# A change to a kernel

A Trainium2 kernel in Tile for eight cores. Each change is traced through the code before it is run; then its result is given, and at the end why.

## The inputs

From the reference program:

~~~python
kernel_name = 'mk_hybrid_d1_jaxref_r8_6f90a3'
~~~

The reference program's inputs, by name, type and shape, before any split over the cores:

~~~text
L0_attn_a_x: bfloat16 [4, 1024, 128]
L0_attn_a_w_attn: bfloat16 [256, 128]
L0_attn_a_b_attn: bfloat16 [256]
L0_attn_a_w_k2: bfloat16 [128, 128]
L0_attn_a_b_k2: bfloat16 [128]
L0_attn_a_w_proj: bfloat16 [128, 128]
L0_attn_a_b_proj: bfloat16 [128]
L0_attn_b_W_in: bfloat16 [128, 512]
L0_attn_b_conv_w: bfloat16 [256, 1, 4]
L0_attn_b_conv_b: bfloat16 [256]
L0_attn_b_W_x: bfloat16 [256, 96]
L0_attn_b_W_dt: bfloat16 [64, 256]
L0_attn_b_b_dt: bfloat16 [256]
L0_attn_b_A_log: bfloat16 [256, 16]
L0_attn_b_D: bfloat16 [256]
L0_attn_b_W_out: bfloat16 [256, 128]
L0_ffn_sw1: bfloat16 [128, 256]
L0_ffn_sw2: bfloat16 [128, 256]
L0_ffn_sw3: bfloat16 [256, 128]
L0_ffn_ew1: bfloat16 [8, 128, 256]
L0_ffn_ew2: bfloat16 [8, 128, 256]
L0_ffn_ew3: bfloat16 [8, 256, 128]
L0_ffn_rw: bfloat16 [128, 8]
L0_ffn_rb: bfloat16 [8]
~~~

## The kernel

This version passes the check below. Parts that the changes do not touch are left out, as marked.

~~~python
import contextlib
import numpy as np
from concourse import mybir, bass
from concourse.libnrt import PhysicalAddress
from concourse.kernels.custom_comms.operand import DstId, remote_transfer
from concourse.kernels.custom_comms.subchip_allgather import plan
A = mybir.ActivationFunctionType
O = mybir.AluOpType
BF, HF, F32, U32 = mybir.dt.bfloat16, mybir.dt.float16, mybir.dt.float32, mybir.dt.uint32
T, D = 1024, 128
LS = [256, 512, 256]
NCH = len(LS)
ST = [sum(LS[:c]) for c in range(NCH)]
SC = 8.0 ** -0.5
def input_shard_spec():
    return {
        "L0_attn_a_x": (("core_a", "core_b"), None, None),
        "L0_attn_a_w_k2": ("hbm", None),
        "L0_attn_a_b_k2": ("hbm",),
        "L0_attn_b_W_dt": (None, "hbm"),
        "L0_attn_b_b_dt": ("hbm",),
        "L0_attn_b_A_log": ("hbm", None),
        "L0_attn_b_D": ("hbm",),
    }
class K:
    pass
def kernel(tc, ins, outs):
    nc = tc.nc
    V, S, G, PE = nc.vector, nc.scalar, nc.gpsimd, nc.tensor
    i_ = lambda n: ins["L0_" + n]
    k = K()
    with contextlib.ExitStack() as st:
        P = st.enter_context(tc.sbuf_pool(name="sb", bufs=1))
        PS = st.enter_context(tc.psum_pool(name="ps", bufs=1))
        DR = st.enter_context(tc.tile_pool(name="dr", bufs=1, space=bass.MemoryType.DRAM))
        def sb(name, shape, dt=HF, bufs=1):
            return P.tile(shape, dt, tag=name, name=name, bufs=bufs)
        def pt_(tag, bufs, shape=None, dt=F32):
            return PS.tile(shape or [128, 512], dt, tag=tag, name=tag, bufs=bufs)
        def sc():
            return pt_("sc", 2, [128, 2, 512])
        def pv():
            return pt_("pv", 1)
        def ab(dt=F32):
            return pt_("ab", 2, [128, 512] if dt == F32 else [128, 1024], dt)
        def acc():
            return pt_("acc", 1)
        def exp_table():
            if k.table != "exp":
                S.preload_act_table_set("natural_log_exp_and_others")
                k.table = "exp"
        def silu_table():
            if k.table != "silu":
                S.preload_act_table_set("silu_and_others")
                k.table = "silu"
        k.table = "exp0"
# ... lines 57 to 63 left out
        def send(slot, src_of, dst_of):
            for arm in tc.SwitchCoreId([mybir.EngineType.Pool], n=128):
                me = plan(2, 0)[arm.pa.phys]
                tr = []
                for d, w in enumerate(me.writes):
                    pa = PhysicalAddress.from_phys(w.dst)
                    tr.append(remote_transfer(
                        dst_ids=[DstId(rid=pa.rid, pnc=pa.pnc)], dma_engine_mask=w.engines,
                        remote_sem=cc.sems[slot].sem, src=src_of(d), dst=dst_of(me.rank)))
                cc.remote_dma_fused(tr)
# ... lines 74 to 77 left out
        ra = pida % 2
        S.preload_act_table_set("exp_and_others")
        ii = np.arange(128)
        table = np.zeros((128, 402), np.float32)
        table[:, 0:128] = np.eye(128)
        blk = (ii[:, None] // 32 == ii[None] // 32) & (ii[:, None] % 32 < 8) & (ii[None] % 32 < 8)
        table[:, 128:256] = blk
        table[:, 256:384] = ii[:, None] < ii[None]
        table[:, 384:392] = np.arange(8)[None]
        table[8::32, 392] = 1.0
        table[:, 393] = 1e-5
        table[0:64, 394:402] = ii[:64, None] // 8 == ii[None, :8]
        tabh = np.zeros((128, 128 + 256), np.float16)
        tabh[:, 0:128] = np.eye(128)
        for f in range(64):
            tabh[f, 128 + (f // 32) * 128 + 32 * ((f // 8) % 4) + f % 8] = 1.0
        vs = np.zeros((256, 64), np.float16)
        for c in range(2):
            for f in range(64):
                vs[c * 128 + 64 * c + f, f] = 1.0
        pat = np.zeros((2, 2048), np.float16)
        pat[0, 8::32] = 1.0
        tabd = nc.inline_tensor(table, name="tabd")
        tabhd = nc.inline_tensor(tabh, name="tabhd")
        vsd = nc.inline_tensor(vs, name="vsd")
        patd = nc.inline_tensor(pat, name="patd")
        xt = sb("xt", [128, 8, D], BF)
        xv = i_("attn_a_x")[0, :, :].rearrange("(n p) d -> p n d", p=128)
        nc.sync.dma_start(out=xt[:, 0:2, :], in_=xv[:, 0:2, :])
        th = sb("th", [128, 384])
        nc.scalar.dma_start(out=th[:], in_=tabhd[:, :])
        wnat = sb("wnat", [64, 3, D], BF)
        wa = i_("attn_a_w_attn")
        nc.sync.dma_start(out=wnat[:, 0, :], in_=wa[bass.ds(r * 64, 64), :])
        nc.sync.dma_start(out=wnat[:, 1, :], in_=wa[bass.ds(r * 64 + 128, 64), :])
        nc.scalar.dma_start(out=wnat[:, 2, :], in_=i_("attn_a_w_k2")[:, :])
        bnat = sb("bnat", [64, 3], BF)
        ba = i_("attn_a_b_attn").rearrange("(a b) -> a b", b=1)
        nc.sync.dma_start(out=bnat[:, 0:1], in_=ba[bass.ds(r * 64, 64), :])
        nc.sync.dma_start(out=bnat[:, 1:2], in_=ba[bass.ds(r * 64 + 128, 64), :])
        nc.scalar.dma_start(out=bnat[:, 2:3], in_=i_("attn_a_b_k2").rearrange("(a b) -> a b", b=1)[:, :])
        nc.sync.dma_start(out=xt[:, 2:6, :], in_=xv[:, 2:6, :])
        vsel = sb("vsel", [128, 64])
        nc.scalar.dma_start(out=vsel[:], in_=vsd[bass.ds(ra * 128, 128), :])
        vaug = sb("vaug", [128, 8, 8, 32])
        yar = sb("yar", [128, 8, 8, 32])
        eau = sb("eau", [128, 8, 8, 32])
        nc.scalar.dma_start(out=vaug[:].rearrange("p a b c -> p (a b c)"), in_=patd[0:1, :].to_broadcast([128, 2048]))
        tab = sb("tab", [128, 402], F32)
        nc.sync.dma_start(out=tab[:], in_=tabd[:, :])
        nc.sync.dma_start(out=xt[:, 6:8, :], in_=xv[:, 6:8, :])
        nc.scalar.dma_start(out=yar[:].rearrange("p a b c -> p (a b c)"), in_=patd[1:2, :].to_broadcast([128, 2048]))
        nc.scalar.dma_start(out=eau[:].rearrange("p a b c -> p (a b c)"), in_=patd[1:2, :].to_broadcast([128, 2048]))
        xo = [sb(f"xo{c}", [128, LS[c] // 256, D], BF) for c in range(NCH)]
        for c in range(NCH):
            nc.sync.dma_start(out=xo[c][:], in_=i_("attn_a_x")[0, bass.ds(r * (LS[c] // 2) + ST[c], LS[c] // 2), :].rearrange("(n p) d -> p n d", p=128))
        wpn = sb("wpn", [128, D], BF)
        nc.sync.dma_start(out=wpn[:], in_=i_("attn_a_w_proj")[:, :])
        bpr = sb("bpr", [1, D], BF)
        nc.sync.dma_start(out=bpr[:], in_=i_("attn_a_b_proj").rearrange("(a b) -> a b", a=1)[:, :])
# ... lines 138 to 169 left out
        nc.sync.dma_start(out=winz[:], in_=win[:, bass.ds(r * 128 + 256, 128)])
        nc.sync.dma_start(out=wdt[:], in_=i_("attn_b_W_dt")[:, :])
        nc.sync.dma_start(out=bdt[:], in_=i_("attn_b_b_dt").rearrange("(a b) -> a b", a=1)[:, :])
        nc.sync.dma_start(out=alog[:], in_=i_("attn_b_A_log")[:, :])
        nc.sync.dma_start(out=dcol[:], in_=i_("attn_b_D").rearrange("(a b) -> a b", b=1)[:, :])
        nc.sync.dma_start(out=wo[:], in_=i_("attn_b_W_out")[:, :].rearrange("(a p) d -> p a d", p=128))
        idf = tab[:, 0:128]
        blockm = tab[:, 128:256]
        strict = tab[:, 256:384]
        iota8 = tab[:, 384:392]
        row8 = tab[:, 392:393]
        epsc = tab[:, 393:394]
        headsel = tab[0:64, 394:402]
        idh = th[:, 0:128]
        sel = th[0:64, 128:384]
        idb = sb("idb", [128, 128], BF)
        ones = sb("ones", [1, 512])
        G.memset(ones[:], 1.0)
        nhalf = sb("nhalf", [128, 8], F32)
        G.memset(nhalf[:], -0.5)
        def rstd(mv, ve, n, act):
            if act:
                exp_table()
                S.activation(ve[:, 0:n], mv[:, 0:n, 1], A.Ln, bias=epsc)
                S.activation(ve[:, 0:n], ve[:, 0:n], A.Exp, scale=-0.5)
            else:
                V.tensor_scalar(ve[:, 0:n], mv[:, 0:n, 1], 1e-5, None, op0=O.add)
                G.tensor_tensor(ve[:, 0:n], ve[:, 0:n], nhalf[:, 0:n], op=O.pow)
        def layernorm(xin, n, xout, act=True):
            stt = sb("stt", [128, 8, 6], F32, 3)
            mv = sb("mv", [128, 8, 2], F32, 3)
            ve = sb("ve", [128, 8], F32, 3)
            for t in range(n):
                V.bn_stats(stt[:, t, :], xin[:, t, :])
            for t in range(n):
                V.bn_aggr(mv[:, t, :], stt[:, t, :])
            rstd(mv, ve, n, act)
            for t in range(n):
                V.tensor_scalar(xout[:, t, :], xin[:, t, :], mv[:, t, 0:1], ve[:, t:t + 1], op0=O.subtract, op1=O.mult)
        V.tensor_copy(idb[:], idh)
        wpad = sb("wpad", [128, 3, 256], BF)
        selb = sb("selb", [64, 256], BF)
        V.tensor_copy(selb[:], sel)
        ps = sc()
        for m in range(3):
            PE.matmul(ps[:, m // 2, (m % 2) * 256:(m % 2) * 256 + 256], lhsT=wnat[:, m, :], rhs=selb[:], start=True, stop=True)
        S.copy(wpad[:, 0:2, :].rearrange("p a b -> p (a b)"), ps[:, 0, :])
        S.copy(wpad[:, 2, :], ps[:, 1, 0:256])
        bcol = sb("bcol", [128, 2, 3], F32)
        bt = sb("bt", [128, 2], F32)
        def biases():
            ps = ab()
            for g in range(2):
                PE.matmul(ps[:, 3 * g:3 * g + 3], lhsT=selb[:, g * 128:(g + 1) * 128], rhs=bnat[:], start=(g == 0), stop=(g == 1))
            V.tensor_copy(bcol[:], ps[:, 0:6].rearrange("p (g m) -> p g m", g=2))
            V.tensor_scalar(bcol[:, :, 1], bcol[:, :, 1], row8, None, op0=O.add)
            V.tensor_scalar(bt[:], bcol[:, :, 2], 0.01 * SC, None, op0=O.mult)
        def bound():
            sq = sb("sq", [64, 2, D], F32)
            nr_ = sb("nr_", [64, 2], F32)
            ba_ = sb("ba_", [64, 2], F32)
            pr_ = sb("pr_", [64, 1], F32)
            mb = sb("mb", [1, 2], F32)
            fl = sb("fl", [1, 1], mybir.dt.int32)
            V.tensor_tensor(sq[:], wnat[:, 0:2, :], wnat[:, 0:2, :], op=O.mult)
            V.tensor_reduce(nr_[:], sq[:], axis=mybir.AxisListType.X, op=O.add)
            half = sb("half", [64, 2], F32)
            G.memset(half[:], 0.5)
            G.tensor_tensor(nr_[:], nr_[:], half[:], op=O.pow)
            V.scalar_tensor_tensor(ba_[:], bnat[:, 0:2], -1.0, bnat[:, 0:2], op0=O.mult, op1=O.max)
            V.scalar_tensor_tensor(nr_[:], nr_[:], 11.32, ba_[:], op0=O.mult, op1=O.add)
            V.tensor_tensor(pr_[:], nr_[:, 0:1], nr_[:, 1:2], op=O.mult)
            ps = ab()
            PE.matmul(ps[0:1, 0:8], lhsT=pr_[:], rhs=headsel, start=True, stop=True)
            V.tensor_reduce(mb[:, 0:1], ps[0:1, 0:8], axis=mybir.AxisListType.X, op=O.max)
            V.tensor_scalar(mb[:, 1:2], mb[:, 0:1], 60.0 / SC, None, op0=O.is_gt)
            V.tensor_copy(fl[:], mb[:, 1:2])
            k.flag = nc.values_load(fl[0:1, 0:1], engines=(mybir.EngineType.PE, mybir.EngineType.DVE), min_val=0, max_val=1)
        def true_max(c):
            with tc.If(k.flag > 0):
                nm = sb("nm", [128, 8, 32], HF)
                mrow = sb("mrow", [128, 8], F32)
                V.memset(nm[:], 0.0)
                for t in range(ST[c] // 128, (ST[c] + LS[c]) // 128):
                    ts = slice(t * 128, t * 128 + 128)
                    for h in range(8):
                        g, j = h // 4, h % 4
                        rows = slice(32 * j, 32 * j + 8)
                        ps = sc()
                        pf = ps[:].rearrange("p a b -> p (a b)")
                        for o in range(0, (t + 1) * 128, 512):
                            w = min(512, (t + 1) * 128 - o)
                            PE.matmul(pf[:, o:o + w], lhsT=qT[rows, g, ts], rhs=kT[rows, g, o:o + w], start=True, stop=True, tile_position=(32 * j, 0))
                        V.scalar_tensor_tensor(pf[:, ts], strict, -1e30, pf[:, ts], op0=O.mult, op1=O.add)
                        V.tensor_reduce(mrow[:, h:h + 1], pf[:, 0:(t + 1) * 128], axis=mybir.AxisListType.X, op=O.max)
                    V.tensor_scalar(nm[:, :, 8], mrow[:], -1.0, None, op0=O.mult)
                    pt = ab(HF)
                    for g in range(2):
                        PE.transpose(pt[:, g * 128:(g + 1) * 128], nm[:, 4 * g:4 * g + 4, :].rearrange("p j i -> p (j i)"), idh)
                    V.tensor_tensor(qT[:, :, ts], qT[:, :, ts], pt[:, 0:256].rearrange("p (g t) -> p g t", g=2), op=O.add)
        xn = sb("xn", [128, 8, D])
        xnT = sb("xnT", [128, T + 1])
        qT = sb("qT", [128, 2, T])
        kT = sb("kT", [128, 2, T])
        qaT = sb("qaT", [128, 2, T])
        kaT = sb("kaT", [128, 2, T])
        katok = sb("katok", [128, 8, 256])
        vsh = sb("vsh", [128, 8, 64])
        k.S = None
        def xnorm(lo, hi, act=False):
            n = (hi - lo) // 128
            layernorm(xt[:, lo // 128:hi // 128], n, xn[:, lo // 128:hi // 128], act)
            ps = ab(HF)
            for t in range(n):
                PE.transpose(ps[:, t * 128:(t + 1) * 128], xn[:, lo // 128 + t, :], idh)
            V.tensor_copy(xnT[:, lo:hi], ps[:, 0:hi - lo])
        def qk(lo, hi):
            w = hi - lo
            for g in range(2):
                gs = slice(g * 128, g * 128 + 128)
                p1 = ab()
                PE.matmul(p1[:, 0:w], lhsT=wpad[:, 0, gs], rhs=xnT[:, lo:hi], start=True, stop=True)
                V.tensor_scalar(qT[:, g, lo:hi], p1[:, 0:w], bcol[:, g, 0:1], None, op0=O.add)
                p1 = ab()
                PE.matmul(p1[:, 0:w], lhsT=wpad[:, 1, gs], rhs=xnT[:, lo:hi], start=True, stop=True)
                S.activation(kT[:, g, lo:hi], p1[:, 0:w], A.Identity, bias=bcol[:, g, 1:2])
        def vproj(lo, hi):
            ps = ab()
            a, n = lo // 128, (hi - lo) // 128
            for t in range(n):
                PE.matmul(ps[:, t * 64:(t + 1) * 64], lhsT=xnT[:, lo + t * 128:lo + t * 128 + 128], rhs=vsel[:], start=(t == 0), stop=(t == n - 1))
            V.tensor_copy(vaug[:, a:a + n, :, 0:8], ps[:, 0:n * 64].rearrange("p (t h i) -> p t h i", t=n, h=8))
        def qaka(lo, hi):
            w = hi - lo
            for g in range(2):
                gs = slice(g * 128, g * 128 + 128)
                V.scalar_tensor_tensor(qaT[:, g, lo:hi], qT[:, g, lo:hi], 0.02, qT[:, g, lo:hi], op0=O.mult, op1=O.min)
                p2 = ab()
                PE.matmul(p2[:, 0:w], lhsT=wpad[:, 2, gs], rhs=xnT[:, lo:hi], start=True, stop=True)
                S.activation(kaT[:, g, lo:hi], p2[:, 0:w], A.Tanh, bias=bt[:, g:g + 1], scale=0.01 * SC)
                V.tensor_scalar(kaT[:, g, lo:hi], kaT[:, g, lo:hi], 0.5 * SC, 0.5 * SC, op0=O.mult, op1=O.add)
        def vshift(ts):
            ps = ab()
            for t in ts:
                o = t * 128 + 1
                PE.matmul(ps[:, (t - ts[0]) * 64:(t - ts[0] + 1) * 64], lhsT=xnT[:, o:o + 128], rhs=vsel[:], start=(t == ts[0]), stop=(t == ts[-1]))
            n = len(ts)
            V.tensor_copy(vsh[:, ts[0]:ts[0] + n, :], ps[:, 0:n * 64].rearrange("p (t f) -> p t f", t=n))
        def katoks(lo, hi):
            a, n = lo // 128, (hi - lo) // 128
            for g in range(2):
                ps = ab(HF)
                for t in range(n):
                    PE.transpose(ps[:, t * 128:(t + 1) * 128], kaT[:, g, lo + t * 128:lo + t * 128 + 128], idh)
                V.tensor_copy(katok[:, a:a + n, g * 128:(g + 1) * 128], ps[:, 0:n * 128].rearrange("p (t f) -> p t f", t=n))
        class Attn:
            def __init__(self, c):
                self.c, self.kb0, self.L, self.s0 = c, ST[c] // 128, LS[c], ST[c]
                kb0 = self.kb0
                if LS[c] == 512:
                    packs = [[(kb, 0)] for kb in range(kb0)] + [[(kb0, 0)], [(kb0 + 1, 1), (kb0 + 3, 3)], [(kb0 + 2, 2)]]
                else:
                    packs = [[(kb, 0), (kb + 1, 0)] for kb in range(0, kb0, 2)] + [[(kb0, 0), (kb0 + 1, 1)]]
                self.work = [(g, pk) for g in range(2) for pk in packs]
                self.i = 0
                self.pend = []
                self.y = [None, None]
                self.done = [False, False]
            def score(self):
                c, L, s0 = self.c, self.L, self.s0
                g, pk = self.work[self.i]
                self.i += 1
                off, segs = 0, []
                for kb, dq in pk:
                    segs.append((kb, dq, off, L - 128 * dq))
                    off += L - 128 * dq
                pts = []
                for jp in range(2):
                    s_ = sc()
                    pt = sb("pt", [128, 2, 512], BF, 4)
                    for kb, dq, o, w in segs:
                        for jj in range(2):
                            j = 2 * jp + jj
                            rows = slice(32 * j, 32 * j + 9)
                            PE.matmul(s_[:, jj, o:o + w], lhsT=kT[rows, g, kb * 128:kb * 128 + 128],
                                      rhs=qT[rows, g, s0 + 128 * dq:s0 + L], start=True, stop=True, tile_position=(32 * j, 0))
                    S.activation(pt[:, :, 0:off], s_[:, :, 0:off], A.Exp, scale=SC)
                    for kb, dq, o, w in segs:
                        if kb >= self.kb0:
                            G.affine_select(out=pt[:, :, o:o + 128], in_=pt[:, :, o:o + 128], pattern=[[0, 2], [1, 128]],
                                            compare_op=O.is_ge, fill=0.0, base=0, channel_multiplier=-1)
                    pts.append(pt)
                self.pend.append((g, pts, segs))
            def pvmm(self):
                g, pts, segs = self.pend.pop(0)
                first = self.y[g] is None
                if first:
                    self.y[g] = pv()
                last = self.kb0 + 2 if self.L == 512 else self.kb0 + 1
                for kb, dq, o, w in segs:
                    for j in range(4):
                        PE.matmul(self.y[g][32 * j:32 * j + 32, 128 * dq:self.L], lhsT=vaug[:, kb, 4 * g + j, :], rhs=pts[j // 2][:, j % 2, o:o + w],
                                  start=first, stop=(kb == last), tile_position=(0, 32 * j))
                    first = False
                if segs[-1][0] == last:
                    self.finish(g)
            def step(self, n=1):
                if k.table == "silu":
                    exp_table()
                for _ in range(n):
                    if self.i < len(self.work):
                        self.score()
                        if len(self.pend) > 1:
                            self.pvmm()
                    elif self.pend:
                        self.pvmm()
            def finish(self, g):
# ... lines 387 to 395 left out
                tsl = slice(kb0, kb0 + n)
                V.tensor_tensor(yar[:, tsl, 4 * g:4 * g + 4, 0:8], yt4[:, :, :, 0:8], rec[:, 0:n].unsqueeze(3).to_broadcast([128, n, 4, 8]), op=O.mult)
                V.tensor_tensor(eau[:, tsl, 4 * g:4 * g + 4, 0:8], vsh[:, tsl].rearrange("p t (h i) -> p t h i", h=8)[:, :, 4 * g:4 * g + 4],
                                yar[:, tsl, 4 * g:4 * g + 4, 0:8], op=O.subtract)
        def ma_scores(t0):
            ma = sb("ma", [128, 4, 4, 128], HF, 2)
            for jp in range(2):
                s_ = sc()
                for tt in range(2):
                    ts = slice((t0 + tt) * 128, (t0 + tt) * 128 + 128)
# ... lines 406 to 413 left out
        def ma_out(c, tp, ma, ysend):
            yT = acc()
            LO = LS[c] // 2
# ... lines 417 to 443 left out
        def ma_all(c, mid=None):
            ysend = sb(f"ysend{c}", [128, 2, 2, LS[c] // 2], HF, 1)
            for tp in range(LS[c] // 256):
                ma_out(c, tp, ma_scores(ST[c] // 128 + 2 * tp), ysend)
                if mid:
                    mid()
            send(c, lambda d: ysend[:, d], lambda s: yfull[c][:, s])
        x1, x2, x3 = [[sb(f"x{i}_{c}", [128, LS[c] // 256, D], F32) for c in range(NCH)] for i in (1, 2, 3)]
# ... lines 452 to 455 left out
        def proj(c):
            n = LS[c] // 256
            cc.wait_inc(cc.sems[c], 16, acquire=[yfull[c][:]], expected_ns=2500)
            ps = ab()
            for t in range(n):
                o = ps[:, t * 128:(t + 1) * 128]
                PE.matmul(o, lhsT=ones[:, 0:128], rhs=bprh[:], start=(t == 0), stop=False)
                for s in range(2):
                    for g in range(2):
                        PE.matmul(o, lhsT=yfull[c][:, s, g, t * 128:(t + 1) * 128], rhs=wpp[:, 2 * s + g, :], start=False, stop=(t == n - 1 and s == 1 and g == 1))
            V.tensor_tensor(fl_(x1[c]), ps[:, 0:n * 128], fl_(xo[c]), op=O.add)
        def normT(tiles, name, act):
            n = len(tiles)
            xf = sb("xf", [128, 2, D], HF, 2)
            stt = sb("stt", [128, 8, 6], F32, 3)
            mv = sb("mv", [128, 8, 2], F32, 3)
            ve = sb("ve", [128, 8], F32, 3)
            for t, x_ in enumerate(tiles):
                V.bn_stats(stt[:, t, :], x_)
            for t in range(n):
                V.bn_aggr(mv[:, t, :], stt[:, t, :])
            rstd(mv, ve, n, act)
            for t, x_ in enumerate(tiles):
                V.tensor_scalar(xf[:, t, :], x_, mv[:, t, 0:1], ve[:, t:t + 1], op0=O.subtract, op1=O.mult)
            ps = ab(HF)
            for t in range(n):
                PE.transpose(ps[:, t * 128:(t + 1) * 128], xf[:, t, :], idh)
            xT = sb(name, [128, 256], HF, 2)
            V.tensor_copy(xT[:, 0:n * 128], ps[:, 0:n * 128])
            return xT
        EXP = [8] + list(range(8))
        class FFN:
            def __init__(self, tiles, big=False, act=True):
                self.tiles, self.n, self.N, self.big = tiles, len(tiles), 128 * len(tiles), big
                self.xT = normT([t[0] for t in tiles], "xT", act)
                self.sl = sb("sl", [128, 9, 512], HF, 1)
            def run(self):
                self.a([8])
                self.gates()
                self.a(range(0, 4))
                self.a(range(4, 8))
                self.b()
# ... lines 498 to 522 left out
            def a(self, es):
                silu_table()
                N = self.N
# ... lines 526 to 589 left out
        tl1 = lambda c: [(x1[c][:, t, :], x2[c][:, t, :]) for t in range(LS[c] // 256)]
        tl2 = lambda c: [(x3[c][:, t, :], x4[c][:, t, :]) for t in range(LS[c] // 256)]
        wk = sb("wk", [128, 2, 4, D])
        cbf = sb("cbf", [128, 2], F32)
        na = sb("na", [128, 16], F32)
        dd = sb("dd", [128, 128])
        dcf = sb("dcf", [128, 1], F32)
        k.h = None
        def late_consts():
            wpz = sb("wpz", [128, 4, 4, 32], BF)
            G.memset(wpz[:], 0.0)
            G.tensor_copy(wpz[:, :, :, 0:8], wpn[:].rearrange("p (s j i) -> p s j i", s=4, j=4))
            ps = ab(BF)
            for s in range(4):
                PE.transpose(ps[:, s * 128:(s + 1) * 128], wpz[:, s].rearrange("p j i -> p (j i)"), idb[:])
            V.tensor_copy(wpp[:].rearrange("p s d -> p (s d)"), ps[:, 0:512])
            bpr2 = sb("bpr2", [1, D], F32)
            G.tensor_scalar(bpr2[:], bpr[:], 2.0, None, op0=O.mult)
            G.tensor_copy(bprh[:], bpr2[:])
            G.memset(xm[0][:, 0:4], 0.0)
            S.activation(na[:], alog[:], A.Exp)
            G.tensor_scalar(na[:], na[:], -1.0, None, op0=O.mult)
            for o in range(2):
                for q in range(4):
                    G.tensor_tensor(wk[:, o, q, :], winx[:, o, :], cwb[:, o, :, q], op=O.mult)
            G.tensor_copy(cbf[:], cb[:])
            G.tensor_copy(dcf[:], dcol[:])
            G.tensor_scalar(dd[:], idf, dcf[:, 0:1], None, op0=O.mult)
        def mamba_in(c, act=True):
            LO = LS[c] // 2
            xT = normT([x2[c][:, t, :] for t in range(LO // 128)], "xT2", act)
            send(NCH + c, lambda d: xT[:, 0:LO], lambda s: xm[c][:, 4 + s * LO:4 + (s + 1) * LO])
        class Mamba:
            def __init__(self, c):
                self.c, self.L = c, LS[c]
            def head(self):
                c, L = self.c, self.L
                cc.wait_inc(cc.sems[NCH + c], 16, acquire=[xm[c][:]], expected_ns=2500)
                silu_table()
                xc = self.xc = sb("xc", [128, 2, 512], HF, 2)
# ... lines 630 to 645 left out
                scr = DR.tile([32, L], HF, tag=f"scr{c}", name=f"scr{c}")
# ... lines 647 to 653 left out
            def softplus(self):
                xc, xds, L = self.xc, self.xds, self.L
                dl = ab()
                PE.matmul(dl[:, 0:L], lhsT=bdt[:], rhs=ones[:, 0:L], start=True, stop=False)
                PE.matmul(dl[:, 0:L], lhsT=wdt[:], rhs=xds[0:64, 0:L], start=False, stop=True)
                t1 = sb("t1", [128, 512], F32)
                self.delta = delta = sb("delta", [128, 512], F32, 2)
                exp_table()
                S.activation(t1[:, 0:L], dl[:, 0:L], A.Abs)
                S.activation(t1[:, 0:L], t1[:, 0:L], A.Exp, scale=-1.0)
                S.activation(t1[:, 0:L], t1[:, 0:L], A.Ln, bias=1.0)
                V.scalar_tensor_tensor(delta[:, 0:L], dl[:, 0:L], 0.0, t1[:, 0:L], op0=O.max, op1=O.add)
                self.u = sb("u", [128, 512], HF, 2)
                V.tensor_tensor(self.u[:, 0:L], delta[:, 0:L], xc[:, 0, 0:L], op=O.mult)
                self.hn = sb("hn", [128, 16], HF, 2)
                self.yp, self.hcs = None, []
            def quad(self, q):
                exp_table()
                L, bc = self.L, self.bcs[q]
                dA, bb = [sb(nm, [128, 4, 512], HF, 2) for nm in ("dA", "bb")]
                hc = hs = sb("hs", [128, 4, 512], HF, 4)
                for n in range(4):
                    S.activation(dA[:, n, 0:L], self.delta[:, 0:L], A.Exp, scale=na[:, 4 * q + n:4 * q + n + 1])
                w = 512 // L
                for n in range(0, 4, w):
                    G.tensor_tensor(bb[:, n:n + w, 0:L], bc[:, 0, n:n + w, 0:L], self.u[:, 0:L].unsqueeze(1).to_broadcast([128, w, L]), op=O.mult)
                for n in range(4):
                    V.tensor_tensor_scan(hs[:, n, 0:L], dA[:, n, 0:L], bb[:, n, 0:L], 0.0 if k.h is None else k.h[:, 4 * q + n:4 * q + n + 1], O.mult, O.add)
                V.tensor_copy(self.hn[:, 4 * q:4 * q + 4], hs[:, :, L - 1])
                for n in range(0, 2, w):
                    G.tensor_tensor(hc[:, n:n + w, 0:L], hs[:, n:n + w, 0:L], bc[:, 1, n:n + w, 0:L], op=O.mult)
                V.tensor_tensor(hc[:, 2:4, 0:L], hs[:, 2:4, 0:L], bc[:, 1, 2:4, 0:L], op=O.mult)
                self.hcs.append(hc)
            def ysum(self, q):
                L = self.L
                if self.yp is None:
                    self.yp = acc()
                    PE.matmul(self.yp[:, 0:L], lhsT=dd[:], rhs=self.xc[:, 0, 0:L], start=True, stop=False)
                for n in range(4):
                    PE.matmul(self.yp[:, 0:L], lhsT=idh, rhs=self.hcs[q][:, n, 0:L], start=False, stop=(q == 3 and n == 3))
            def tail(self):
                for q in range(4):
                    self.ysum(q)
                k.h = self.hn
                c, L = self.c, self.L
                ym = sb("ym", [128, 512], HF, 2)
                V.tensor_tensor(ym[:, 0:L], self.yp[:, 0:L], self.zs[:, 0:L], op=O.mult)
                send(2 * NCH + c, lambda d: ym[:, d * (L // 2):(d + 1) * (L // 2)], lambda s: yrec[c][:, s])
        def mamba_out(c):
            n = LS[c] // 256
            cc.wait_inc(cc.sems[2 * NCH + c], 16, acquire=[yrec[c][:]], expected_ns=2500)
            ps = ab()
            for t in range(n):
                for s in range(2):
                    PE.matmul(ps[:, t * 128:(t + 1) * 128], lhsT=yrec[c][:, s, t * 128:(t + 1) * 128], rhs=wo[:, s, :], start=(t == 0 and s == 0), stop=(t == n - 1 and s == 1))
            V.tensor_tensor(fl_(x3[c]), ps[:, 0:n * 128], fl_(x2[c]), op=O.add)
        def bcast(c):
            cc.remote_dma_broadcast_einops(every[c][:], fl_(x4[c]), remote_sem=cc.sems[3 * NCH + c], repeat="R p f -> S p R f")
        def store(c):
            n = LS[c] // 256
            cc.wait_inc(cc.sems[3 * NCH + c], 16, acquire=[every[c][:]], expected_ns=3000)
            ev = every[c][:].rearrange("p (b r) (t d) -> p b r t d", b=4, t=n)
            ov = outs[0][:, ST[c]:ST[c] + LS[c], :].rearrange("b (r t p) d -> p b r t d", r=2, t=n)
            for r_ in range(2):
                for t in range(n):
                    (nc.sync if r_ else nc.scalar).dma_start(out=ov[:, :, r_, t], in_=ev[:, :, r_, t])
        R = [(0, 256), (256, 768), (768, 1024)]
        with tc.manual_schedule(engines={mybir.EngineType.Activation}):
            G.memset(xnT[:, T:T + 1], 0.0)
            xnorm(*R[0])
            biases()
            qk(*R[0])
            vproj(*R[0])
            bound()
            AT = [Attn(c) for c in range(NCH)]
            M = [Mamba(c) for c in range(NCH)]
            true_max(0)
            AT[0].step(1)
            xnorm(*R[1])
            vshift([0, 1])
            qaka(*R[0])
            katoks(*R[0])
            AT[0].step(4)
            qk(*R[1])
            vproj(*R[1])
            late_consts()
            true_max(1)
            AT[1].step(1)
            ma_all(0, lambda: AT[1].step(2))
            qaka(*R[1])
            xnorm(*R[2])
            qk(*R[2])
            vproj(*R[2])
            qaka(*R[2])
            true_max(2)
            with tc.high_priority(offset=300):
                proj(0)
                f = FFN(tl1(0), act=False)
                f.run()
                mamba_in(0, act=False)
            vshift([2, 3, 4, 5, 6, 7])
            katoks(*R[1])
            katoks(*R[2])
            AT[1].step(5)
            with tc.high_priority(offset=300):
                M[0].head()
                M[0].softplus()
            AT[1].step(20)
            M[0].quad(0)
            M[0].quad(1)
            ma_all(1)
            M[0].quad(2)
            M[0].quad(3)
            M[0].tail()
            AT[2].step(2)
            with tc.high_priority(offset=300):
                proj(1)
                f = FFN(tl1(1))
                f.run()
                mamba_in(1)
            AT[2].step(20)
            ma_all(2)
            with tc.high_priority(offset=300):
                M[1].head()
                M[1].softplus()
            M[1].quad(0)
            M[1].quad(1)
            with tc.high_priority(offset=300):
                proj(2)
                mamba_out(0)
                f = FFN(tl1(2) + tl2(0), big=True)
                f.run()
                bcast(0)
                mamba_in(2)
            M[1].quad(2)
            M[1].quad(3)
            M[1].tail()
            M[2].head()
            M[2].softplus()
            store(0)
            M[2].quad(0)
            M[2].quad(1)
            with tc.high_priority(offset=300):
                mamba_out(1)
                f = FFN(tl2(1), big=True)
                f.run()
                bcast(1)
            M[2].quad(2)
            M[2].quad(3)
            M[2].tail()
            store(1)
            mamba_out(2)
            f = FFN(tl2(2), big=True)
            f.run()
            bcast(2)
            store(2)
~~~

## The check

Each version is built for the chip and then run in the instruction-level simulator with its race detector on. The run must end, and the outputs must be finite and agree with the reference within bounds. A version can fail by a data race, a semaphore race, a deadlock, NaN or inf, wrong values, a read of memory that it has not written, or a refusal by the build. The simulator fills memory that was never written with NaN and refuses most reads of bytes that still belong to an earlier tile. Tile gives a tile its slot at its first write; tiles of one tag take their slots in the order in which the code first writes them, while other ready work may be reordered; a deadlock over slots is found when the kernel is built.

## Change 1, to the kernel above

~~~diff
--- before.py
+++ after.py
@@ -78,15 +78,15 @@
         ra = pida % 2
         S.preload_act_table_set("exp_and_others")
         ii = np.arange(128)
-        table = np.zeros((128, 402), np.float32)
+        table = np.zeros((128, 384), np.float32)
+        tsm = np.zeros((128, 18), np.float32)
         table[:, 0:128] = np.eye(128)
         blk = (ii[:, None] // 32 == ii[None] // 32) & (ii[:, None] % 32 < 8) & (ii[None] % 32 < 8)
         table[:, 128:256] = blk
         table[:, 256:384] = ii[:, None] < ii[None]
-        table[:, 384:392] = np.arange(8)[None]
-        table[8::32, 392] = 1.0
-        table[:, 393] = 1e-5
-        table[0:64, 394:402] = ii[:64, None] // 8 == ii[None, :8]
+        tsm[:, 0:8] = np.arange(8)[None]
+        tsm[8::32, 8] = 1.0
+        tsm[0:64, 10:18] = ii[:64, None] // 8 == ii[None, :8]
         tabh = np.zeros((128, 128 + 256), np.float16)
         tabh[:, 0:128] = np.eye(128)
         for f in range(64):
@@ -98,6 +98,7 @@
         pat = np.zeros((2, 2048), np.float16)
         pat[0, 8::32] = 1.0
         tabd = nc.inline_tensor(table, name="tabd")
+        tsmd = nc.inline_tensor(tsm, name="tsmd")
         tabhd = nc.inline_tensor(tabh, name="tabhd")
         vsd = nc.inline_tensor(vs, name="vsd")
         patd = nc.inline_tensor(pat, name="patd")
@@ -107,25 +108,25 @@
         th = sb("th", [128, 384])
         nc.scalar.dma_start(out=th[:], in_=tabhd[:, :])
         wnat = sb("wnat", [64, 3, D], BF)
-        wa = i_("attn_a_w_attn")
-        nc.sync.dma_start(out=wnat[:, 0, :], in_=wa[bass.ds(r * 64, 64), :])
-        nc.sync.dma_start(out=wnat[:, 1, :], in_=wa[bass.ds(r * 64 + 128, 64), :])
+        wa = i_("attn_a_w_attn").rearrange("(m h p) d -> p m h d", m=2, h=2)
         nc.scalar.dma_start(out=wnat[:, 2, :], in_=i_("attn_a_w_k2")[:, :])
+        nc.sync.dma_start(out=wnat[:, 0:2, :].unsqueeze(2), in_=wa[:, :, bass.ds(r, 1), :])
         bnat = sb("bnat", [64, 3], BF)
-        ba = i_("attn_a_b_attn").rearrange("(a b) -> a b", b=1)
-        nc.sync.dma_start(out=bnat[:, 0:1], in_=ba[bass.ds(r * 64, 64), :])
-        nc.sync.dma_start(out=bnat[:, 1:2], in_=ba[bass.ds(r * 64 + 128, 64), :])
+        ba = i_("attn_a_b_attn").rearrange("(m h p) -> p m h", m=2, h=2)
+        nc.sync.dma_start(out=bnat[:, 0:2].unsqueeze(2), in_=ba[:, :, bass.ds(r, 1)])
         nc.scalar.dma_start(out=bnat[:, 2:3], in_=i_("attn_a_b_k2").rearrange("(a b) -> a b", b=1)[:, :])
+        tsmall = sb("tsmall", [128, 18], F32)
+        nc.scalar.dma_start(out=tsmall[:], in_=tsmd[:, :])
         nc.sync.dma_start(out=xt[:, 2:6, :], in_=xv[:, 2:6, :])
         vsel = sb("vsel", [128, 64])
         nc.scalar.dma_start(out=vsel[:], in_=vsd[bass.ds(ra * 128, 128), :])
+        nc.sync.dma_start(out=xt[:, 6:8, :], in_=xv[:, 6:8, :])
         vaug = sb("vaug", [128, 8, 8, 32])
         yar = sb("yar", [128, 8, 8, 32])
         eau = sb("eau", [128, 8, 8, 32])
         nc.scalar.dma_start(out=vaug[:].rearrange("p a b c -> p (a b c)"), in_=patd[0:1, :].to_broadcast([128, 2048]))
-        tab = sb("tab", [128, 402], F32)
+        tab = sb("tab", [128, 384], F32)
         nc.sync.dma_start(out=tab[:], in_=tabd[:, :])
-        nc.sync.dma_start(out=xt[:, 6:8, :], in_=xv[:, 6:8, :])
         nc.scalar.dma_start(out=yar[:].rearrange("p a b c -> p (a b c)"), in_=patd[1:2, :].to_broadcast([128, 2048]))
         nc.scalar.dma_start(out=eau[:].rearrange("p a b c -> p (a b c)"), in_=patd[1:2, :].to_broadcast([128, 2048]))
         xo = [sb(f"xo{c}", [128, LS[c] // 256, D], BF) for c in range(NCH)]
@@ -176,10 +177,9 @@
         idf = tab[:, 0:128]
         blockm = tab[:, 128:256]
         strict = tab[:, 256:384]
-        iota8 = tab[:, 384:392]
-        row8 = tab[:, 392:393]
-        epsc = tab[:, 393:394]
-        headsel = tab[0:64, 394:402]
+        iota8 = tsmall[:, 0:8]
+        row8 = tsmall[:, 8:9]
+        headsel = tsmall[0:64, 10:18]
         idh = th[:, 0:128]
         sel = th[0:64, 128:384]
         idb = sb("idb", [128, 128], BF)
@@ -187,34 +187,18 @@
         G.memset(ones[:], 1.0)
         nhalf = sb("nhalf", [128, 8], F32)
         G.memset(nhalf[:], -0.5)
-        def rstd(mv, ve, n, act):
-            if act:
-                exp_table()
-                S.activation(ve[:, 0:n], mv[:, 0:n, 1], A.Ln, bias=epsc)
-                S.activation(ve[:, 0:n], ve[:, 0:n], A.Exp, scale=-0.5)
-            else:
-                V.tensor_scalar(ve[:, 0:n], mv[:, 0:n, 1], 1e-5, None, op0=O.add)
-                G.tensor_tensor(ve[:, 0:n], ve[:, 0:n], nhalf[:, 0:n], op=O.pow)
-        def layernorm(xin, n, xout, act=True):
-            stt = sb("stt", [128, 8, 6], F32, 3)
-            mv = sb("mv", [128, 8, 2], F32, 3)
-            ve = sb("ve", [128, 8], F32, 3)
-            for t in range(n):
-                V.bn_stats(stt[:, t, :], xin[:, t, :])
-            for t in range(n):
-                V.bn_aggr(mv[:, t, :], stt[:, t, :])
-            rstd(mv, ve, n, act)
-            for t in range(n):
-                V.tensor_scalar(xout[:, t, :], xin[:, t, :], mv[:, t, 0:1], ve[:, t:t + 1], op0=O.subtract, op1=O.mult)
-        V.tensor_copy(idb[:], idh)
+        def rstd(mv, ve, n):
+            V.tensor_scalar(ve[:, 0:n], mv[:, 0:n, 1], 1e-5, None, op0=O.add)
+            G.tensor_tensor(ve[:, 0:n], ve[:, 0:n], nhalf[:, 0:n], op=O.pow)
         wpad = sb("wpad", [128, 3, 256], BF)
         selb = sb("selb", [64, 256], BF)
-        V.tensor_copy(selb[:], sel)
-        ps = sc()
-        for m in range(3):
-            PE.matmul(ps[:, m // 2, (m % 2) * 256:(m % 2) * 256 + 256], lhsT=wnat[:, m, :], rhs=selb[:], start=True, stop=True)
-        S.copy(wpad[:, 0:2, :].rearrange("p a b -> p (a b)"), ps[:, 0, :])
-        S.copy(wpad[:, 2, :], ps[:, 1, 0:256])
+        def weights():
+            V.tensor_copy(selb[:], sel)
+            ps = sc()
+            for m in range(3):
+                PE.matmul(ps[:, m // 2, (m % 2) * 256:(m % 2) * 256 + 256], lhsT=wnat[:, m, :], rhs=selb[:], start=True, stop=True)
+            S.copy(wpad[:, 0:2, :].rearrange("p a b -> p (a b)"), ps[:, 0, :])
+            S.copy(wpad[:, 2, :], ps[:, 1, 0:256])
         bcol = sb("bcol", [128, 2, 3], F32)
         bt = sb("bt", [128, 2], F32)
         def biases():
@@ -224,33 +208,35 @@
             V.tensor_copy(bcol[:], ps[:, 0:6].rearrange("p (g m) -> p g m", g=2))
             V.tensor_scalar(bcol[:, :, 1], bcol[:, :, 1], row8, None, op0=O.add)
             V.tensor_scalar(bt[:], bcol[:, :, 2], 0.01 * SC, None, op0=O.mult)
-        def bound():
-            sq = sb("sq", [64, 2, D], F32)
-            nr_ = sb("nr_", [64, 2], F32)
+        sq = sb("sq", [64, 2, D], F32)
+        nr_ = sb("nr_", [64, 2], F32)
+        half = sb("half", [64, 2], F32)
+        G.memset(half[:], 0.5)
+        def bound1():
+            V.tensor_tensor(sq[:], wnat[:, 0:2, :], wnat[:, 0:2, :], op=O.mult)
+            V.tensor_reduce(nr_[:], sq[:], axis=mybir.AxisListType.X, op=O.add)
+            G.tensor_tensor(nr_[:], nr_[:], half[:], op=O.pow)
+        def bound2():
             ba_ = sb("ba_", [64, 2], F32)
             pr_ = sb("pr_", [64, 1], F32)
-            mb = sb("mb", [1, 2], F32)
+            mb = sb("mb", [1, 1], F32)
             fl = sb("fl", [1, 1], mybir.dt.int32)
-            V.tensor_tensor(sq[:], wnat[:, 0:2, :], wnat[:, 0:2, :], op=O.mult)
-            V.tensor_reduce(nr_[:], sq[:], axis=mybir.AxisListType.X, op=O.add)
-            half = sb("half", [64, 2], F32)
-            G.memset(half[:], 0.5)
-            G.tensor_tensor(nr_[:], nr_[:], half[:], op=O.pow)
             V.scalar_tensor_tensor(ba_[:], bnat[:, 0:2], -1.0, bnat[:, 0:2], op0=O.mult, op1=O.max)
             V.scalar_tensor_tensor(nr_[:], nr_[:], 11.32, ba_[:], op0=O.mult, op1=O.add)
             V.tensor_tensor(pr_[:], nr_[:, 0:1], nr_[:, 1:2], op=O.mult)
             ps = ab()
             PE.matmul(ps[0:1, 0:8], lhsT=pr_[:], rhs=headsel, start=True, stop=True)
-            V.tensor_reduce(mb[:, 0:1], ps[0:1, 0:8], axis=mybir.AxisListType.X, op=O.max)
-            V.tensor_scalar(mb[:, 1:2], mb[:, 0:1], 60.0 / SC, None, op0=O.is_gt)
-            V.tensor_copy(fl[:], mb[:, 1:2])
-            k.flag = nc.values_load(fl[0:1, 0:1], engines=(mybir.EngineType.PE, mybir.EngineType.DVE), min_val=0, max_val=1)
-        def true_max(c):
+            V.tensor_reduce(mb[:], ps[0:1, 0:8], axis=mybir.AxisListType.X, op=O.max)
+            V.tensor_scalar(fl[:], mb[:], 60.0 / SC, None, op0=O.is_gt)
+            k.fl = fl
+        def flag():
+            k.flag = nc.values_load(k.fl[0:1, 0:1], engines=(mybir.EngineType.PE, mybir.EngineType.DVE), min_val=0, max_val=1)
+        def true_max(cs):
             with tc.If(k.flag > 0):
                 nm = sb("nm", [128, 8, 32], HF)
                 mrow = sb("mrow", [128, 8], F32)
                 V.memset(nm[:], 0.0)
-                for t in range(ST[c] // 128, (ST[c] + LS[c]) // 128):
+                for t in range(ST[cs[0]] // 128, (ST[cs[-1]] + LS[cs[-1]]) // 128):
                     ts = slice(t * 128, t * 128 + 128)
                     for h in range(8):
                         g, j = h // 4, h % 4
@@ -276,12 +262,23 @@
         katok = sb("katok", [128, 8, 256])
         vsh = sb("vsh", [128, 8, 64])
         k.S = None
-        def xnorm(lo, hi, act=False):
-            n = (hi - lo) // 128
-            layernorm(xt[:, lo // 128:hi // 128], n, xn[:, lo // 128:hi // 128], act)
+        xst = sb("xst", [128, 8, 6], F32)
+        xmv = sb("xmv", [128, 8, 2], F32)
+        xve = sb("xve", [128, 8], F32)
+        def xstats(lo, hi):
+            a, b = lo // 128, hi // 128
+            for t in range(a, b):
+                V.bn_stats(xst[:, t, :], xt[:, t, :])
+            for t in range(a, b):
+                V.bn_aggr(xmv[:, t, :], xst[:, t, :])
+            rstd(xmv[:, a:b], xve[:, a:b], b - a)
+        def xapply(lo, hi):
+            a, n = lo // 128, (hi - lo) // 128
             ps = ab(HF)
+            for t in range(a, a + n):
+                V.tensor_scalar(xn[:, t, :], xt[:, t, :], xmv[:, t, 0:1], xve[:, t:t + 1], op0=O.subtract, op1=O.mult)
             for t in range(n):
-                PE.transpose(ps[:, t * 128:(t + 1) * 128], xn[:, lo // 128 + t, :], idh)
+                PE.transpose(ps[:, t * 128:(t + 1) * 128], xn[:, a + t, :], idh)
             V.tensor_copy(xnT[:, lo:hi], ps[:, 0:hi - lo])
         def qk(lo, hi):
             w = hi - lo
@@ -398,7 +395,7 @@
                 V.tensor_tensor(eau[:, tsl, 4 * g:4 * g + 4, 0:8], vsh[:, tsl].rearrange("p t (h i) -> p t h i", h=8)[:, :, 4 * g:4 * g + 4],
                                 yar[:, tsl, 4 * g:4 * g + 4, 0:8], op=O.subtract)
         def ma_scores(t0):
-            ma = sb("ma", [128, 4, 4, 128], HF, 2)
+            ma = sb("w4", [128, 4, 512], HF, 4)[:].rearrange("p j (a q) -> p j a q", q=128)
             for jp in range(2):
                 s_ = sc()
                 for tt in range(2):
@@ -464,7 +461,7 @@
                     for g in range(2):
                         PE.matmul(o, lhsT=yfull[c][:, s, g, t * 128:(t + 1) * 128], rhs=wpp[:, 2 * s + g, :], start=False, stop=(t == n - 1 and s == 1 and g == 1))
             V.tensor_tensor(fl_(x1[c]), ps[:, 0:n * 128], fl_(xo[c]), op=O.add)
-        def normT(tiles, name, act):
+        def normT(tiles, name):
             n = len(tiles)
             xf = sb("xf", [128, 2, D], HF, 2)
             stt = sb("stt", [128, 8, 6], F32, 3)
@@ -474,7 +471,7 @@
                 V.bn_stats(stt[:, t, :], x_)
             for t in range(n):
                 V.bn_aggr(mv[:, t, :], stt[:, t, :])
-            rstd(mv, ve, n, act)
+            rstd(mv, ve, n)
             for t, x_ in enumerate(tiles):
                 V.tensor_scalar(xf[:, t, :], x_, mv[:, t, 0:1], ve[:, t:t + 1], op0=O.subtract, op1=O.mult)
             ps = ab(HF)
@@ -485,9 +482,9 @@
             return xT
         EXP = [8] + list(range(8))
         class FFN:
-            def __init__(self, tiles, big=False, act=True):
+            def __init__(self, tiles, big=False):
                 self.tiles, self.n, self.N, self.big = tiles, len(tiles), 128 * len(tiles), big
-                self.xT = normT([t[0] for t in tiles], "xT", act)
+                self.xT = normT([t[0] for t in tiles], "xT")
                 self.sl = sb("sl", [128, 9, 512], HF, 1)
             def run(self):
                 self.a([8])
@@ -596,6 +593,7 @@
         dcf = sb("dcf", [128, 1], F32)
         k.h = None
         def late_consts():
+            V.tensor_copy(idb[:], idh)
             wpz = sb("wpz", [128, 4, 4, 32], BF)
             G.memset(wpz[:], 0.0)
             G.tensor_copy(wpz[:, :, :, 0:8], wpn[:].rearrange("p (s j i) -> p s j i", s=4, j=4))
@@ -606,6 +604,7 @@
             bpr2 = sb("bpr2", [1, D], F32)
             G.tensor_scalar(bpr2[:], bpr[:], 2.0, None, op0=O.mult)
             G.tensor_copy(bprh[:], bpr2[:])
+        def late_consts2():
             G.memset(xm[0][:, 0:4], 0.0)
             S.activation(na[:], alog[:], A.Exp)
             G.tensor_scalar(na[:], na[:], -1.0, None, op0=O.mult)
@@ -615,9 +614,9 @@
             G.tensor_copy(cbf[:], cb[:])
             G.tensor_copy(dcf[:], dcol[:])
             G.tensor_scalar(dd[:], idf, dcf[:, 0:1], None, op0=O.mult)
-        def mamba_in(c, act=True):
+        def mamba_in(c):
             LO = LS[c] // 2
-            xT = normT([x2[c][:, t, :] for t in range(LO // 128)], "xT2", act)
+            xT = normT([x2[c][:, t, :] for t in range(LO // 128)], "xT2")
             send(NCH + c, lambda d: xT[:, 0:LO], lambda s: xm[c][:, 4 + s * LO:4 + (s + 1) * LO])
         class Mamba:
             def __init__(self, c):
@@ -666,14 +665,22 @@
                 self.u = sb("u", [128, 512], HF, 2)
                 V.tensor_tensor(self.u[:, 0:L], delta[:, 0:L], xc[:, 0, 0:L], op=O.mult)
                 self.hn = sb("hn", [128, 16], HF, 2)
-                self.yp, self.hcs = None, []
+                self.yp, self.hcs, self.dAs = None, [], []
+            def decay(self, qs=range(4)):
+                exp_table()
+                L = self.L
+                per = 512 // L
+                for q in qs:
+                    if q % per == 0:
+                        w4 = sb("w4", [128, 4, 512], HF, 4)[:].rearrange("p a b -> p (a b)")[:, 0:4 * per * L].rearrange("p (a b) -> p a b", b=L)
+                    dA = w4[:, q % per * 4:q % per * 4 + 4]
+                    for n in range(4):
+                        S.activation(dA[:, n, 0:L], self.delta[:, 0:L], A.Exp, scale=na[:, 4 * q + n:4 * q + n + 1])
+                    self.dAs.append(dA)
             def quad(self, q):
-                exp_table()
                 L, bc = self.L, self.bcs[q]
-                dA, bb = [sb(nm, [128, 4, 512], HF, 2) for nm in ("dA", "bb")]
+                dA, bb = self.dAs[q], sb("bb", [128, 4, 512], HF, 2)
                 hc = hs = sb("hs", [128, 4, 512], HF, 4)
-                for n in range(4):
-                    S.activation(dA[:, n, 0:L], self.delta[:, 0:L], A.Exp, scale=na[:, 4 * q + n:4 * q + n + 1])
                 w = 512 // L
                 for n in range(0, 4, w):
                     G.tensor_tensor(bb[:, n:n + w, 0:L], bc[:, 0, n:n + w, 0:L], self.u[:, 0:L].unsqueeze(1).to_broadcast([128, w, L]), op=O.mult)
@@ -718,89 +725,102 @@
                 for t in range(n):
                     (nc.sync if r_ else nc.scalar).dma_start(out=ov[:, :, r_, t], in_=ev[:, :, r_, t])
         R = [(0, 256), (256, 768), (768, 1024)]
-        with tc.manual_schedule(engines={mybir.EngineType.Activation}):
-            G.memset(xnT[:, T:T + 1], 0.0)
-            xnorm(*R[0])
-            biases()
-            qk(*R[0])
-            vproj(*R[0])
-            bound()
-            AT = [Attn(c) for c in range(NCH)]
-            M = [Mamba(c) for c in range(NCH)]
-            true_max(0)
-            AT[0].step(1)
-            xnorm(*R[1])
-            vshift([0, 1])
-            qaka(*R[0])
-            katoks(*R[0])
-            AT[0].step(4)
-            qk(*R[1])
+        ET = mybir.EngineType
+        with tc.manual_schedule(engines={ET.Activation}):
+            with tc.manual_schedule(engines={ET.DVE, ET.PE, ET.Pool}):
+                G.memset(xnT[:, T:T + 1], 0.0)
+                xstats(*R[0])
+                weights()
+                xapply(*R[0])
+                bound1()
+                biases()
+                bound2()
+                qk(*R[0])
+                flag()
+                xstats(256, 1024)
+                AT = [Attn(c) for c in range(NCH)]
+                M = [Mamba(c) for c in range(NCH)]
+                true_max([0])
+                AT[0].score()
+                xapply(*R[1])
+                vproj(*R[0])
+                AT[0].score()
+                vshift([0, 1])
+                qaka(*R[0])
+                xapply(*R[2])
+                AT[0].pvmm()
+                katoks(*R[0])
+                AT[0].pvmm()
+                qk(*R[1])
+                qk(*R[2])
+                true_max([1, 2])
+            AT[1].step(1)
             vproj(*R[1])
             late_consts()
-            true_max(1)
-            AT[1].step(1)
             ma_all(0, lambda: AT[1].step(2))
+            with tc.high_priority(offset=300):
+                proj(0)
+                f = FFN(tl1(0))
+            vproj(*R[2])
+            late_consts2()
+            AT[1].step(2)
             qaka(*R[1])
-            xnorm(*R[2])
-            qk(*R[2])
-            vproj(*R[2])
             qaka(*R[2])
-            true_max(2)
-            with tc.high_priority(offset=300):
-                proj(0)
-                f = FFN(tl1(0), act=False)
+            with tc.high_priority(offset=300):
                 f.run()
-                mamba_in(0, act=False)
             vshift([2, 3, 4, 5, 6, 7])
             katoks(*R[1])
             katoks(*R[2])
-            AT[1].step(5)
+            AT[1].step(2)
+            with tc.high_priority(offset=300):
+                mamba_in(0)
+            AT[1].step(20)
             with tc.high_priority(offset=300):
                 M[0].head()
                 M[0].softplus()
-            AT[1].step(20)
+            M[0].decay()
             M[0].quad(0)
             M[0].quad(1)
             ma_all(1)
+            AT[2].step(2)
             M[0].quad(2)
             M[0].quad(3)
-            M[0].tail()
-            AT[2].step(2)
             with tc.high_priority(offset=300):
                 proj(1)
                 f = FFN(tl1(1))
                 f.run()
+            M[0].tail()
+            with tc.high_priority(offset=300):
                 mamba_in(1)
             AT[2].step(20)
             ma_all(2)
             with tc.high_priority(offset=300):
                 M[1].head()
                 M[1].softplus()
-            M[1].quad(0)
-            M[1].quad(1)
+            M[1].decay()
+            for q in range(4):
+                M[1].quad(q)
             with tc.high_priority(offset=300):
                 proj(2)
                 mamba_out(0)
                 f = FFN(tl1(2) + tl2(0), big=True)
                 f.run()
-                bcast(0)
                 mamba_in(2)
-            M[1].quad(2)
-            M[1].quad(3)
             M[1].tail()
-            M[2].head()
-            M[2].softplus()
+            bcast(0)
+            with tc.high_priority(offset=300):
+                M[2].head()
+                M[2].softplus()
+            M[2].decay()
             store(0)
-            M[2].quad(0)
-            M[2].quad(1)
+            for q in range(4):
+                M[2].quad(q)
             with tc.high_priority(offset=300):
                 mamba_out(1)
                 f = FFN(tl2(1), big=True)
                 f.run()
-                bcast(1)
-            M[2].quad(2)
-            M[2].quad(3)
             M[2].tail()
+            bcast(1)
             store(1)
             mamba_out(2)
             f = FFN(tl2(2), big=True)
~~~

### Trace

1. Hunks in order.
 - Constants: `table` shrinks to 384 columns. `tsm` [128,18] takes iota at 0:8, row8 at 8 and headsel at 10:18; `epsc` goes.
 - Loads: `wnat[:, 0:2]` and `bnat[:, 0:2]` become one DMA each over a rearranged source; `tsmall` is loaded on the scalar queue; the `xt[:, 6:8]` load moves earlier.
 - `rstd` loses its Ln/Exp arm; `layernorm` splits into `xstats`/`xapply` with `xst`, `xmv`, `xve`; `weights()` and `bound1/bound2/flag` are cut out; `fl` is written directly as int32; `true_max` takes a list.
 - `ma_scores` and the new `decay` share tag `w4` (4 bufs, [128,4,512] fp16), replacing `ma` (2) and `dA` (2).
 - `idb` moves into `late_consts`; `late_consts2` is cut off from it.
 - The main sequence is reordered, with an inner `manual_schedule` of DVE, PE and Pool.

2. Weight DMA. `"(m h p) d -> p m h d", m=2, h=2` gives row m·128 + h·64 + p. With `bass.ds(r, 1)` on h, this is r·64 + p for m=0 and r·64 + 128 + p for m=1, the two old starts when p is 64, which needs 256 rows. The old reads reached row 255 at r=1. With any other row count p would not match the 64 partitions of `wnat` and the build would refuse. Destination `wnat[:, 0:2, :].unsqueeze(2)` is [64,2,1,128] and the source is [64,2,1,128]. The partition comes only from dim 0 on the SBUF side, as the Trainium skill's SBUF page requires. The bias is [64,2,1] on both sides, with the same index sum.

3. Small table. Is any column read under its old number? `iota8` is 0:8, `row8` is 8:9 and `headsel` is 10:18 on rows 0:64, matching the writes `tsm[:, 0:8]`, `tsm[8::32, 8]` and `tsm[0:64, 10:18]`. Column 9 is zero and unread. The only printed use of `epsc` was in the removed arm. `headsel` is fp32 against fp32 `pr_`, both from partition 0.

4. `fl`: `V.tensor_scalar(fl[:], mb[:], 60.0 / SC, None, op0=O.is_gt)` writes 0 or 1 to int32 in SBUF from an fp32 value, where VectorE converts on write. `k.fl = fl` precedes `flag()`, and `flag()` precedes `true_max([0])`.

5. LayerNorm. `xstats(0,256)` uses a=0, b=2. `xstats(256,1024)` uses a=2, b=8, so `rstd(xmv[:, 2:8], xve[:, 2:8], 6)` writes `xve[:, 2:8]`, with `nhalf` eight wide. `xapply(256,768)` reads t=2..5 and `xapply(768,1024)` reads t=6,7, all written. Pool touches only SBUF. Its transposes fill 512 of 1024 fp16 columns, inside one bank.

6. First reads in the new order. `weights()` writes `selb` and `wpad` before `biases()` and `qk`. `AT[0].score()` needs `qT`, `kT` of 0:256, done by `qk(*R[0])`. `vshift([0, 1])` reads xnT columns 1:257; column 256 comes from `xapply(*R[1])`, two lines above. The first `pvmm` calls `finish(0)`, whose printed lines read `vsh[:, 0:2]`; these are written. `true_max([1, 2])` runs t=2..7 and reads keys to 1024, after `qk(*R[2])`. `idb` is written at the top of `late_consts` before its transposes.

7. Attention steps. AT[0] has two work items: two scores use 4 `pt` tiles (bufs 4), then two `pvmm`. Each `sc` pair is freed by its Exp. AT[1] has ten items. `step(1)`: score 1. `mid` step(2): scores 2,3 and pv 1,2. `step(2)`: scores 4,5 and pv 3,4. Does pv 5 (block 4, which equals `last`) call `finish` before vsh[2:6] exists? pv 5 occurs in the `AT[1].step(2)` after `vshift([2, 3, 4, 5, 6, 7])`; it does not. pv 3 and 4 need `vaug` blocks 2, 3 and 5, written by `vproj(*R[1])`. `step(20)` drains the rest. AT[2] has eight items; its blocks 6,7 come from `vproj(*R[2])`, earlier.

8. Inner schedule: with DVE, PE, Pool and ACT in code order, could one wait on a later line? `ab` (2) tiles are each evacuated by the function that takes them. `pv` (1) is freed by `finish(0)` before y[1] is written. `pt` needs exactly 4 before the first `pvmm`. Nothing there needs a slot released by a later line.

9. Tag `w4`, slots 0..3 in first-write order. ma_all(0): tile 1 (slot 0). M[0].decay, L=256, `per`=2: q=0 takes tile 2, q=2 takes tile 3. ma_all(1): tile 4 in slot 3, tile 5 in slot 0, freed by ma_out(0). ma_all(2): tile 6 likely takes the slot of tile 2, read last by M[0].quad(1). M[1].decay, `per`=1: tiles 7..10 then likely take the slots of tile 3 (M[0].quad(3)), tiles 4 and 5 (ma_all(1)) and tile 6 (ma_all(2)). All those readers are earlier in code, so ACT, in order, cannot block on its own later work. M[2].decay: tiles 11, 12 follow all of M[1].quad. No cycle closes.

10. The view for L=256: [128,2048] split as a=8, b=256; quad q uses rows (q%2)·4 to +4, all written by Exp before the scan. For L=512, a=4, b=512. In `ma_scores`, [128,4,512] becomes [128,4,4,128], the old `ma` shape. The fill lines in `ma_scores` are left out, as is most of `ma_out`.

11. Other Mamba slots. `hs` has 4 bufs: M[0] holds four until `M[0].tail()`, which comes before M[1].quad(0); M[1] until its tail, before M[2].quad. `k.h` is M[0].hn when M[1].quad is traced and M[1].hn for M[2]. `acc` is filled and read within `tail`. `na`, `wk`, `dd` and `xm[0][:, 0:4]` are set by `late_consts2`, before `M[0].head()`; the memset is disjoint from the remote write at column 4 on. The body of `head` is left out.

12. ACT tables. `qaka` for R1 and R2 runs before `f.run()`, so the printed code has not asked for silu; Tanh is in the exp set per the Trainium skill's ScalarE page. With the Ln arm gone, `k.table` stays silu after f.run. Then `AT[2].step(20)` or `AT[1].step(2)` switches back, and `decay` calls `exp_table()` itself. `quad` no longer uses ACT. ACT is in code order, so the traced state matches execution.

13. Waits and sends. `proj(0)`, raised by 300, now directly follows `ma_all(0)`. Could its wait be placed on an engine before that send's producers? `cc.wait_inc` is library code whose ordering against the send is not printed. Old `proj(1)`, raised by 300 too, sat after `ma_all(1)`, two quads, a tail and two attention steps. That makes a cycle unlikely but does not prove it absent. `M[2].head()` is raised too, but so is `mamba_in(2)`, which stands ahead of it. Each sem slot still gets one send and one wait of 16. `bcast(0)` precedes `store(0)`, and `bcast(1)` precedes `store(1)`.

14. Space: `ma` and `dA` gave 16 KiB per partition, and `w4` takes 16 KiB. The x statistics add a few hundred bytes, which is small.

15. Weighing. No fault is established. The riskiest new access is the `w4` sharing between `decay` and `ma_scores`; it closes because M[0].quad(2), M[0].quad(3) and both `ma_all` calls precede `M[1].decay()`. What stays open is the raised `proj(0)` wait, which would be a deadlock, and the rearranged weight DMA, which would be a build refusal. The forecast is a pass.

Verdict before the run: it passes the check (chance of passing: 80 in 100).

### Result

The version passed the check.

## Why change 1 passed

A near version read memory that it had not written, or went out of bounds:

~~~text
concourse.bass_interp.WorkerFailure: Worker process crashed during simulation: 1 (exit code 1), 2 (exit code 1), 3 (exit code 1), 4 (exit code 1), 5 (exit code 1), 6 (exit code 1), 7 (exit code 1), 8 (exit code 1)
Worker 1 raised RuntimeError: Attempt to read data for sbuf tensor bprh_231 (id: 82) accessed memory that's uninitialized
(The other workers' errors are in this exception's `raised`, and on stderr.)
~~~

From that version to this one:

~~~diff
--- before.py
+++ after.py
@@ -605,4 +605,5 @@
             G.tensor_scalar(bpr2[:], bpr[:], 2.0, None, op0=O.mult)
             G.tensor_copy(bprh[:], bpr2[:])
+        def late_consts2():
             G.memset(xm[0][:, 0:4], 0.0)
             S.activation(na[:], alog[:], A.Exp)
@@ -756,4 +757,5 @@
             AT[1].step(1)
             vproj(*R[1])
+            late_consts()
             ma_all(0, lambda: AT[1].step(2))
             with tc.high_priority(offset=300):
@@ -761,5 +763,5 @@
                 f = FFN(tl1(0))
             vproj(*R[2])
-            late_consts()
+            late_consts2()
             AT[1].step(2)
             qaka(*R[1])
~~~

The place most easily broken is the first read of `bprh` and `wpp` in the moved `proj(0)`. `proj` issues `PE.matmul(o, lhsT=ones[:, 0:128], rhs=bprh[:], start=(t == 0), stop=False)` and reads `wpp[:, 2 * s + g, :]`. In the printed code both are written only in `late_consts`, by `G.tensor_copy(bprh[:], bpr2[:])` and `V.tensor_copy(wpp[:]...)`.

Change 1 moves `proj(0)` up, right behind `ma_all(0, ...)`. What keeps it right is the `late_consts()` line before `ma_all(0, ...)`, so the writers are traced ahead of the readers and Tile has a write to wait for.

The near version had one undivided `late_consts()` in the place where `late_consts2()` now stands, after `vproj(*R[2])` and so after `proj(0)`. Tile derives dependencies from the accesses in traced order, so the matmul had no earlier write to wait for. All eight workers crashed, and worker 1 names the tensor: "sbuf tensor bprh_231 ... uninitialized". The message names no instruction, but the only printed read of `bprh` is the bias matmul of `proj`, and `proj(0)` is the only call of it traced before that `late_consts()`.

The rest (`na`, `wk`, `dd`, `cbf`, `dcf`, the memset of `xm[0][:, 0:4]`) can stay late: outside `late_consts2` itself, the printed readers of `na` and `dd` come after `M[0].head()`, and the readers of `wk` and `cbf` are not printed.

On a chip. No chip run of this version is shown, and a pass in the simulator leaves that open.

The trace in hindsight. The forecast was right, but the trace did not test the deciding place. Step 6 lists first reads and stops at `idb` inside `late_consts`; `bprh` and `wpp`, written there and read by the moved `proj(0)`, are never checked. Of the constants, step 11 checks only those set by `late_consts2`. Step 6 also miscounts a distance: `xapply(*R[1])` stands three lines above `vshift([0, 1])`, not two, though the order it relies on is right.

Step 13 doubted whether the wait of `proj(0)` could be "placed on an engine before that send's producers". By default `cc.wait_inc` executes nothing and holds no engine; later accesses of `yfull[0]` wait for the count.

The pass settles both open doubts of step 15 for build and simulator: no deadlock arose, and the rearranged weight load was accepted. Steps 10 and 11 left `ma_scores`, `ma_out` and `head` partly unread.

To carry over. When a consumer is moved earlier or a block of constants is split, list every tile that the consumer reads and confirm that its writer is traced before it, because Tile orders a read only behind writes already in the code.
